# A change to a kernel

A Trainium2 kernel in raw Bass. Each change is traced through the code before it is run; then its result is given, and at the end why.

## The inputs

From the reference program:

~~~python
kernel_name = 'mk_flamingo_gated_d2_seqx_r8_aa52e5'
~~~

The reference program's inputs, by name, type and shape:

~~~text
x: float32 [32, 128, 128]
ctx_1024: float32 [32, 77, 128]
mask_BxSxS2_ik1: int32 [32, 128, 77]
mask_BxS2_bf0: bool [32, 77]
g_xattn: float32 [2]
g_ffn: float32 [2]
L0_xattn_Wq: float32 [128, 128]
L0_xattn_bq: float32 [128]
L0_xattn_Wk: float32 [128, 128]
L0_xattn_bk: float32 [128]
L0_xattn_Wv: float32 [128, 128]
L0_xattn_bv: float32 [128]
L0_xattn_ln_gamma: float32 [128]
L0_xattn_ln_beta: float32 [128]
L0_ffn_up: float32 [8, 256, 128]
L0_ffn_gate: float32 [8, 256, 128]
L0_ffn_down: float32 [8, 128, 256]
L0_ffn_router: float32 [8, 128]
L0_ffn_w_up_s: float32 [256, 128]
L0_ffn_w_gate_s: float32 [256, 128]
L0_ffn_w_down_s: float32 [128, 256]
L1_xattn_Wq: float32 [128, 128]
L1_xattn_bq: float32 [128]
L1_xattn_Wk: float32 [128, 128]
L1_xattn_bk: float32 [128]
L1_xattn_Wv: float32 [128, 128]
L1_xattn_bv: float32 [128]
L1_xattn_Wo: float32 [128, 128]
L1_xattn_bo: float32 [128]
L1_xattn_logit_scale: float32 [16]
L1_xattn_bias_table: float32 [257, 16]
L1_ffn_tile_sigs: float32 [8, 128]
L1_ffn_W: float32 [8, 128, 128]
L1_ffn_b: float32 [8, 128]
~~~

## The kernel

This version passes the check below. Parts that the changes do not touch are left out, as marked.

~~~python
from contextlib import ExitStack
import concourse.bass as bass
import numpy as np
from concourse import mybir
F32 = mybir.dt.float32
BF16 = mybir.dt.bfloat16
I32 = mybir.dt.int32
U32 = mybir.dt.uint32
U8 = mybir.dt.uint8
ALU = mybir.AluOpType
ACT = mybir.ActivationFunctionType
AX = mybir.AxisListType
B, S, D = 32, 128, 128
SK = 77
E, H = 8, 256
HC = H // 128
NH, HD = 16, 8
HG = 4
NCH = NH // HG
T = 8
NTILE = 40
SLOTS = NTILE * 128
SPARE = 512
AHEAD = 1
TILES, UP, DOWN = 4, 1, 4
TURNS = (NTILE + DOWN) // TILES
PAIR = 2
NG = B // PAIR
EPS = 1e-5
NEG = -3.0e38
PADDED = -(2.0 ** 100)
C_IDENT = 0
C_TRI = C_IDENT + 128
C_HEAD = C_TRI + 128
C_RANK = C_HEAD + HG
C_SEG = C_RANK + E
C_TILE = C_SEG + E * B
C_ROW = C_TILE + NTILE
C_SPARE = C_ROW + B
C_END = C_SPARE + 4
def constants():
    c = np.zeros((128, C_END), np.float32)
    p = np.arange(128)
    c[:, C_IDENT:C_TRI] = np.eye(128)
    c[:, C_TRI:C_HEAD] = p[:, None] < p[None, :]
    c[:, C_HEAD:C_RANK] = p[:, None] // HD % HG == np.arange(HG)[None, :]
    c[:, C_RANK:C_SEG] = E - np.arange(E)
    c[:, C_SEG:C_TILE] = np.arange(E * B) % B != 0
    c[:, C_TILE:C_ROW] = 128 * np.arange(NTILE)
    c[:, C_ROW:C_SPARE] = SPARE + 128 * np.arange(B)[None, :] + p[:, None]
    r = 4 * p[:, None] + np.arange(4)[None, :]
    c[:, C_SPARE:C_END] = r % SPARE
    return c
def wait(eng, sem, value):
    if isinstance(value, int) and value <= 0:
        return
    eng.wait_ge(sem, value)
def apart(eng, started):
    eng.wait_ge(started, 1)
def pipeline(eng, n, stages, ways=2, begin=None):
    first = min(lag for _, lag in stages)
    stages = [(stage, lag - first) for stage, lag in stages]
    span = max(lag for _, lag in stages)
    head = -(-(span + ways) // ways)
    tail = -(-(n + span) // ways)
    def turn(i):
        if begin:
            begin(i)
        for u in range(ways):
            for stage, lag in stages:
                item = ways * i + u - lag
                if isinstance(item, int) and not 0 <= item < n:
                    continue
                stage(item, (u - lag) % ways)
    for i in range(head):
        turn(i)
    with eng.Fori(head, n // ways) as i:
        turn(i)
    for i in range(n // ways, tail):
        turn(i)
def landed(eng, sems, item, way):
    eng.wait_ge(sems[way], 16 // len(sems) * (item - way) + 16)
def free(eng, sems, item, way):
    if not (isinstance(item, int) and item < len(sems)):
        eng.wait_ge(sems[way], 16 // len(sems) * (item - way))
def phase(f):
    def run(nc, *rest):
        with ExitStack() as own:
            def sb(name, shape, dt=F32):
                return own.enter_context(nc.sbuf_tensor(name, shape, dt))
            f(nc, sb, *rest)
    return run
def build(nc, a, out):
    with ExitStack() as ctx:
        def sb(name, shape, dt=F32):
            return ctx.enter_context(nc.sbuf_tensor(name, shape, dt))
        def sem(name):
            return ctx.enter_context(nc.semaphore(name))
        def sems(stem, names):
            return {n: sem(f"{stem}_{n}") for n in names.split()}
        banks = ctx.enter_context(nc.psum_tensor("bank", [128, 8, 512], F32))
        bank = [banks[:, i, :] for i in range(8)]
        sorted_x = nc.dram_tensor("sorted_x", (SLOTS, D + 1), F32).ap()
        routed = nc.dram_tensor("routed", (SPARE + B * S, D), F32).ap()
        wide_qk = nc.dram_tensor("wide_qk", (NH, S, SK), F32).ap()
        X = sb("X", [128, B, D])
        LG = sb("LG", [128, B, E])
        XN = sb("XN", [128, B, D + 1])
        XNT = sb("XNT", [128, B, S])
        K1T = sb("K1T", [128, B, SK])
        V1 = sb("V1", [SK, B, D])
        stats0 = sb("stats0", [128, B, 6])
        nmean0 = sb("nmean0", [128, B])
        nb0 = sb("nb0", [128, B])
        var0 = sb("var0", [128, B])
        rstd0 = sb("rstd0", [128, B])
        cst = sb("cst", [128, C_END])
        ident = cst[:, C_IDENT:C_TRI]
        tri = cst[:, C_TRI:C_HEAD]
        headmask = cst[:, C_HEAD:C_RANK]
        rankrow = cst[:, C_RANK:C_SEG]
        segments = cst[:, C_SEG:C_TILE]
        tilestart = cst[0:1, C_TILE:C_ROW]
        ones = sb("ones", [128, 128])
        onesb = sb("onesb", [128, 128], BF16)
        zeros = sb("zeros", [128, PAIR])
        blank = sb("blank", [128, 4, D + 1])
        power = sb("power", [128, B])
        eps = sb("eps", [128, 1])
        minus = sb("minus", [128, 1])
        gates = sb("gates", [128, 4])
        tg = sb("tg", [128, 4])
        wqT = sb("wqT", [128, D])
        wkT = sb("wkT", [128, D])
        wqk = sb("wqk", [128, D])
        cols = sb("cols", [128, 8])
        m0 = sb("m0", [128, 1])
        uq = sb("uq", [128, 1])
        c0 = sb("c0", [1, 1])
        wv01 = sb("wv01", [128, 2 * D])
        bv01 = sb("bv01", [SK, 2 * D])
        gain = sb("gain", [128, D])
        shift = sb("shift", [128, D])
        wk1 = sb("wk1", [128, D])
        wq1 = sb("wq1", [128, D])
        wo1 = sb("wo1", [128, D])
        bo1 = sb("bo1", [128, D])
        router = sb("router", [128, E])
        qscale = sb("qscale", [128, 1])
        qbias = sb("qbias", [128, 1])
        wgs = sb("wgs", [128, H])
        wus = sb("wus", [128, H])
        wds = sb("wds", [128, HC, D])
        wgu = sb("wgu", [128, E, 2 * H])
        wdn = sb("wdn", [128, E, HC * D])
        sgn = sb("sgn", [128, T])
        w2 = sb("w2", [128, T, D])
        b2 = sb("b2", [T, D])
        biasQ = sb("biasQ", [128, NH, SK])
        padR = sb("padR", [128, B, SK], BF16)
        nmax = sb("nmax", [128, B])
        slot = sb("slot", [128, B], U32)
        turn_experts = sb("turn_experts", [1, TURNS], I32)
        s_w = sem("s_w")
        s_late = sem("s_late")
        s_x = [sem(f"s_x{q}") for q in range(4)]
        s_zero = sem("s_zero")
        s_set = sem("s_set")
        s_pe0 = sem("s_pe0")
        s_act0 = sem("s_act0")
        s_dve0 = sem("s_dve0")
        s_pool0 = sem("s_pool0")
        s_stat = sem("s_stat")
        s_var = sem("s_var")
        s_window = sem("s_window")
        s_bias = sem("s_bias")
        padRi = sb("padRi", [1, B * SK], U8)
        row = lambda v: v.rearrange("(o n) -> o n", o=1)
        column = lambda v: v.rearrange("(n o) -> n o", o=1)
        early = [
            (wqT[:, :], a["wqT0"]), (wkT[:, :], a["wkT0"]),
            (cols[:, 0:1], column(a["bq0"])), (cols[:, 1:2], column(a["bk0"])),
            (cols[:, 2:3], column(a["bq1"])), (cols[:, 3:4], column(a["bk1"])),
            (cols[:, 4:5], column(a["logit_scale"])),
            (gates[:, 0:2], row(a["g_xattn"]).to_broadcast([128, 2])),
            (gates[:, 2:4], row(a["g_ffn"]).to_broadcast([128, 2])),
            (wv01[:, 0:D], a["wv0"]), (wv01[:, D:2 * D], a["wv1"]),
            (bv01[:, 0:D], row(a["bv0"]).to_broadcast([SK, D])),
            (bv01[:, D:2 * D], row(a["bv1"]).to_broadcast([SK, D])),
            (gain[:, :], row(a["gamma"]).to_broadcast([128, D])),
            (shift[:, :], row(a["beta"]).to_broadcast([128, D])),
            (wk1[:, :], a["wk1"]), (router[:, :], a["router"]), (cst[:, :], a["cst"]),
        ]
        late = [
            (bo1[:, :], row(a["bo1"]).to_broadcast([128, D])),
            (wq1[:, :], a["wq1"]), (wo1[:, :], a["wo1"]),
            (wgs[:, :], a["wgs"]), (wus[:, :], a["wus"]),
            (wds[:, :, :], a["wds"]),
            (padRi[:, :], row(a["pad"])),
            (sgn[:, :], a["sigs"]), (w2[:, :, :], a["w2"]), (b2[:, :], a["b2"]),
        ]
        n_late = len(late) + 2 * NG
        QB = B // 4
        with nc.Block() as block:
            @block.sync
            def _(sp):
                for q in range(4):
                    sp.dma_start(X[:, QB * q:QB * q + QB, :],
                                 a["x"][QB * q:QB * q + QB].rearrange("b s d -> s b d")).then_inc(s_x[q], 16)
                sp.wait_ge(s_w, 16 * len(early))
                sp.dma_start(wide_qk, bass.AP(tensor=a["table"].tensor, offset=128,
                                              ap=[[a["table"].shape[1], NH], [-1, 128], [1, SK]])).then_inc(s_window, 16)
                for dst, src in late:
                    sp.dma_start(dst, src).then_inc(s_late, 16)
            @block.gpsimd
            def _(pool):
                nc.gpsimd.memset(padR[:, :, :], 0.0)
                for q in range(4):
                    k = slice(QB * q, QB * q + QB)
                    pool.wait_ge(s_var, q + 1)
                    nc.gpsimd.tensor_tensor(rstd0[:, k], var0[:, k], power[:, 0:QB], ALU.pow).then_inc(s_pool0, 1)
                    pool.wait_ge(s_pool0, 2 * q + 1)
                    nc.gpsimd.tensor_tensor(nb0[:, k], nmean0[:, k], rstd0[:, k], ALU.mult).then_inc(s_pool0, 1)
            @block.scalar
            def _(act):
                for dst, src in early:
                    act.dma_start(dst, src).then_inc(s_w, 16)
                act.wait_ge(s_w, 16 * len(early))
                nc.scalar.activation(tg[:, :], gates[:, :], ACT.Tanh).then_inc(s_act0, 1)
                nc.scalar.activation(qscale[:, :], cols[:, 4:5], ACT.Exp).then_inc(s_act0, 1)
                act.wait_ge(s_pe0, 1)
                nc.scalar.activation(wqk[:, :], bank[0][:, 0:D], ACT.Copy).then_inc(s_act0, 1)
                nc.scalar.activation(m0[:, :], bank[0][:, D:D + 1], ACT.Copy, scale=D ** -0.5).then_inc(s_act0, 1)
                nc.scalar.activation(uq[:, :], bank[0][:, D + 1:D + 2], ACT.Copy).then_inc(s_act0, 1)
                nc.scalar.activation(c0[:, :], bank[0][0:1, D + 2:D + 3], ACT.Copy, scale=D ** -0.5).then_inc(s_act0, 1)
            @block.tensor
            def _(pe):
                pe.wait_ge(s_w, 16 * len(early))
                nc.tensor.matmul(bank[0][:, 0:D], wkT[:, :], wqT[:, :], start=True, stop=True)
                nc.tensor.matmul(bank[0][:, D:D + 1], wqT[:, :], cols[:, 1:2], start=True, stop=True)
                nc.tensor.matmul(bank[0][:, D + 1:D + 2], wkT[:, :], cols[:, 0:1], start=True, stop=True)
                nc.tensor.matmul(bank[0][0:1, D + 2:D + 3], cols[:, 0:1], cols[:, 1:2],
                                 start=True, stop=True).then_inc(s_pe0, 1)
            @block.vector
            def _(dve):
                nc.vector.memset(blank[:, :, :], 0.0).then_inc(s_set, 1)
                nc.vector.memset(zeros[:, :], 0.0)
                nc.vector.memset(minus[:, :], -1.0)
                nc.vector.memset(ones[:, :], 1.0)
                nc.vector.memset(onesb[:, :], 1.0)
                nc.vector.memset(power[:, :], -0.5).then_inc(s_set, 1)
                nc.vector.memset(eps[:, :], EPS).then_inc(s_set, 1)
                step = [0]
                def then(ins):
                    step[0] += 1
                    ins.then_inc(s_stat, 1)
                    dve.wait_ge(s_stat, step[0])
                for q in range(4):
                    k = slice(QB * q, QB * q + QB)
                    var, mean = var0[:, k], nmean0[:, k]
                    me, mo = stats0[:, k, 1], stats0[:, k, 4]
                    dve.wait_ge(s_x[q], 16)
                    for b in range(QB * q, QB * q + QB):
                        last = nc.vector.bn_stats(stats0[:, b, :], X[:, b, :])
                    then(last)
                    then(nc.vector.tensor_tensor(var, me, mo, ALU.subtract))
                    then(nc.vector.scalar_tensor_tensor(out=var, in0=var, scalar=D / 4.0, in1=var,
                                                        op0=ALU.mult, op1=ALU.mult))
                    then(nc.vector.tensor_tensor(mean, stats0[:, k, 2], stats0[:, k, 5], ALU.add))
                    then(nc.vector.tensor_tensor(var, var, mean, ALU.add))
                    then(nc.vector.tensor_tensor(mean, me, mo, ALU.add))
                    then(nc.vector.tensor_scalar(mean, mean, -0.5, None, ALU.mult))
                    nc.vector.tensor_scalar(var, var, 1.0 / D, EPS, ALU.mult, ALU.add).then_inc(s_var, 1)
                dve.wait_ge(s_w, 16 * len(early))
                dve.wait_ge(s_set, 1)
                nc.vector.tensor_copy(blank[:, :, D], cst[:, C_SPARE:C_END])
                dve.wait_ge(s_act0, 2)
                for t in (gain, shift):
                    nc.vector.tensor_scalar(t[:, :], t[:, :], tg[:, 0:1], None, ALU.mult)
                nc.vector.tensor_scalar(qscale[:, :], qscale[:, :], 4.0, HD ** -0.5, ALU.min, ALU.mult).then_inc(s_dve0, 1)
                dve.wait_ge(s_dve0, 1)
                nc.vector.tensor_tensor(qbias[:, :], cols[:, 2:3], qscale[:, :], ALU.mult)
                rows = cst[:, C_ROW:C_SPARE].rearrange("p (b o) -> p b o", o=1)
                nc.vector.tensor_copy(XN[:, :, D:D + 1], rows).then_inc(s_dve0, 1)
        attend_0(nc, sem, sems, bank, a, locals())
        route(nc, sem, sems, bank, locals())
# ... lines 287 to 289 left out
def attend_0(nc, sb, sem, sems, bank, a, m):
    X, XN, XNT, K1T, V1, LG = (m[k] for k in ("X", "XN", "XNT", "K1T", "V1", "LG"))
    nb0, rstd0, power, ident, ones, zeros = (m[k] for k in ("nb0", "rstd0", "power", "ident", "ones", "zeros"))
    wqk, m0, uq, c0, wk1, cols = (m[k] for k in ("wqk", "m0", "uq", "c0", "wk1", "cols"))
# ... lines 294 to 296 left out
    PK = PAIR * SK
# ... lines 298 to 300 left out
    M = [sb(f"M{u}", [128, PK]) for u in two]
# ... lines 302 to 306 left out
    P = [sb(f"P{u}", [128, PAIR, SK]) for u in two]
    PT = [sb(f"PT{u}", [SK, PAIR, S]) for u in two]
# ... lines 309 to 324 left out
    U = bU[:, 0:PAIR * (D + 1)].rearrange("p (b d) -> p b d", b=PAIR)
# ... lines 326 to 329 left out
    with nc.Block() as block:
        @block.sync
        def _(sp):
            def load(g, u):
                wait(sp, s["kv_m"], g - 1)
                sp.dma_start(ctxT[u][:, :], a["ctxT"][:, bass.ds(g, 1), :].rearrange("p g k -> p (g k)")).then_inc(l_ctx[u], 16)
                wait(sp, s["mb"], g - 1)
                sp.dma_start(mask[u][:, :, :], a["mask"][:, bass.ds(PAIR * g, PAIR), :]).then_inc(l_mask[u], 16)
            def weights(g, u):
                for dst, src in ((m["wgu"], a["wgu"]), (m["wdn"], a["wdn"])):
                    parts = lambda v: v.rearrange("p e h -> p (e h)").rearrange("p (g h) -> p g h", g=NG)
                    sp.dma_start(parts(dst[:, :, :])[:, bass.ds(g, 1), :], parts(src)[:, bass.ds(g, 1), :]).then_inc(m["s_late"], 16)
            pipeline(sp, NG, [(load, 0), (weights, 0)])
# ... lines 343 to 377 left out
                    last = nc.tensor.transpose(bPT[0:SK, b * 128:b * 128 + 128], P[u][:, b, :], ident)
                last.then_inc(s["pT"], 1)
            def weigh(g, u):
                pe.wait_ge(s["pTs"], g + 1)
                pe.wait_ge(s["vev"], g + 1)
                wait(pe, s["t1"], g)
                for b in range(PAIR):
                    last = nc.tensor.matmul(U[:, b, :], PT[u][:, b, :], V0[u][:, b, :], start=True, stop=True)
                last.then_inc(s["u"], 1)
            def norm1_T(g, u):
                pe.wait_ge(s["xn1"], g + 1)
                wait(pe, s["xT2s"], g)
                for b in range(PAIR):
                    last = nc.tensor.transpose(bT2[:, b * 128:b * 128 + 128], xn1[u][:, b, :], ident)
                last.then_inc(s["xT2"], 1)
            def logits(g, u):
                pe.wait_ge(s["xT2s"], g + 1)
                wait(pe, s["lgs"], g)
                for b in range(PAIR):
                    last = nc.tensor.matmul(bLG[:, b * E:b * E + E], xn1T[u][:, b, :], router[:, :], start=True, stop=True)
                last.then_inc(s["lg"], 1)
            pipeline(pe, NG, [
                (project, 1), (norm_T, 0), (logits, 6), (probs_T, 2), (norm1_T, 5), (scores, 1), (weigh, 2)])
        @block.scalar
        def _(act):
            def exps(g, u):
                act.wait_ge(s["mx"], g + 1)
                wait(act, s["pT"], g - 1)
                for b in range(PAIR):
                    last = nc.scalar.activation(P[u][:, b, :], sm[u][:, b, :], ACT.Exp, bias=nmax[:, bass.ds(PAIR * g + b, 1)])
                last.then_inc(s["ex"], 1)
            def norm_T(g, u):
                act.wait_ge(s["xT"], g + 1)
                wait(act, s["sc"], g - 1)
                nc.scalar.activation(xnT[u][:, :, :].rearrange("p b s -> p (b s)"), bXT[:, 0:PAIR * S],
                                     ACT.Copy).then_inc(s["xnT"], 1)
            def probs_T(g, u):
                act.wait_ge(s["pT"], g + 1)
                wait(act, s["u"], g - 1)
                nc.scalar.activation(PT[u][:, :, :].rearrange("p b s -> p (b s)"), bPT[0:SK, 0:PAIR * S],
                                     ACT.Copy).then_inc(s["pTs"], 1)
            def keys(g, u):
                act.wait_ge(s["kv_m"], g + 1)
                wait(act, s["sc"], g - 1)
                nc.scalar.activation(M[u][:, :], bMK[:, 0:PK], ACT.Identity, bias=m0[:, 0:1], scale=D ** -0.5)
                nc.scalar.activation(K1T[:, bass.ds(PAIR * g, PAIR), :], bMK[:, PK:2 * PK].rearrange("p (b k) -> p b k", b=PAIR),
                                     ACT.Identity, bias=cols[:, 3:4])
                nc.scalar.activation(crow[u][:, :], bMK[0:1, 2 * PK:3 * PK], ACT.Identity, bias=c0[:, 0:1],
                                     scale=D ** -0.5).then_inc(s["mev"], 1)
            def norm1_T(g, u):
                act.wait_ge(s["xT2"], g + 1)
                wait(act, s["lg"], g - 1)
                src = bT2[:, 0:PAIR * S].rearrange("p (b s) -> p b s", b=PAIR)
                nc.scalar.activation(xn1T[u][:, :, :], src, ACT.Copy)
                nc.scalar.activation(XNT[:, bass.ds(PAIR * g, PAIR), :], src, ACT.Copy).then_inc(s["xT2s"], 1)
            def logits(g, u):
                act.wait_ge(s["lg"], g + 1)
                nc.scalar.activation(LG[:, bass.ds(PAIR * g, PAIR), :], bLG[:, 0:PAIR * E].rearrange("p (b e) -> p b e", b=PAIR),
                                     ACT.Copy).then_inc(s["lgs"], 1)
            def norm(g, u):
                wait(act, s["xT"], g - 1)
                for b in range(PAIR):
                    i = PAIR * g + b
                    last = nc.scalar.activation(xn[u][:, b:b + 1, :], X[:, bass.ds(i, 1), :], ACT.Identity,
                                                bias=nb0[:, bass.ds(i, 1)], scale=rstd0[:, bass.ds(i, 1)])
                last.then_inc(s["xn"], 1)
            def norm1(g, u):
                act.wait_ge(s["nb"], g + 1)
                wait(act, s["xT2"], g - 1)
                wait(act, s["xn1c"], g - 1)
                for b in range(PAIR):
                    last = nc.scalar.activation(xn1[u][:, b:b + 1, :], X[:, bass.ds(PAIR * g + b, 1), :], ACT.Identity,
                                                bias=nb1[u][:, b:b + 1], scale=r1[u][:, b:b + 1])
                last.then_inc(s["xn1"], 1)
            pipeline(act, NG, [
                (probs_T, 3), (logits, 7), (norm1_T, 6), (norm, 0), (exps, 2), (norm1, 5), (keys, 1),
                (norm_T, 0)])
        @block.vector
        def _(dve):
            for u in two:
                last = nc.vector.memset(V0[u][:, :, D:D + 1], 1.0)
            last.then_inc(s["set"], 1)
            def mask_bias(g, u):
                landed(dve, l_mask, g, u)
                wait(dve, s["sm"], g - 1)
                nc.vector.tensor_scalar(mbias[u][:, :, :], mask[u][:, :, :], 0.0, NEG, ALU.is_equal,
                                        ALU.mult).then_inc(s["mb"], 1)
            def masked(g, u):
                dve.wait_ge(s["sc"], g + 1)
                dve.wait_ge(s["mb"], g + 1)
                wait(dve, s["ex"], g - 1)
                flat = lambda t: t.rearrange("p b k -> p (b k)")
                nc.vector.tensor_tensor(flat(sm[u][:, :, :]), flat(mbias[u][:, :, :]), bS[:, 0:PK], ALU.add).then_inc(s["sm"], 1)
                dve.wait_ge(s["sm"], g + 1)
                nc.vector.tensor_reduce(nmax[:, bass.ds(PAIR * g, PAIR)], sm[u][:, :, :], AX.X, ALU.max, negate=True).then_inc(s["mx"], 1)
            def values(g, u):
                dve.wait_ge(s["kv_v"], g + 1)
                wait(dve, s["u"], g - 1)
                src = bV[0:SK, :].rearrange("p (b l d) -> p b l d", b=PAIR, l=2)
                bv = bv01[:, :].rearrange("p (l d) -> p l d", l=2)
                for layer, dst in ((0, V0[u][:, :, 0:D]), (1, V1[:, bass.ds(PAIR * g, PAIR), :])):
                    last = nc.vector.tensor_tensor(dst, src[:, :, layer, :],
                                                   bv[:, layer:layer + 1, :].to_broadcast([SK, PAIR, D]), ALU.add)
                last.then_inc(s["vev"], 1)
            def attend_stats(g, u):
                dve.wait_ge(s["u"], g + 1)
                wait(dve, s["vru"], g - 1)
                wait(dve, s["x1"], g - 1)
                for b in range(PAIR):
                    last = nc.vector.bn_stats(st[u][:, b, :], U[:, b, 0:D])
                last.then_inc(s["ust"], 1)
                nc.vector.tensor_scalar(es[u][:, :], U[:, :, D], EPS ** 0.5, None, ALU.mult)
                apart(dve, started)
                dve.wait_ge(s["ust"], g + 1)
                for b in range(PAIR):
                    last = nc.vector.bn_aggr(mv[u][:, b, :], st[u][:, b, :])
                last.then_inc(s["umv"], 1)
                dve.wait_ge(s["umv"], g + 1)
                for b in range(PAIR):
                    last = nc.vector.scalar_tensor_tensor(out=t1[u][:, b, :], in0=U[:, b, 0:D], scalar=mv[u][:, b, 0:1],
                                                          in1=gain[:, :], op0=ALU.subtract, op1=ALU.mult)
                last.then_inc(s["t1"], 1)
            def residual(g, u):
                dve.wait_ge(s["vru"], g + 1)
                dve.wait_ge(s["xb"], g + 1)
                dve.wait_ge(s["t1"], g + 1)
                wait(dve, s["nb"], g - 1)
                for b in range(PAIR):
                    last = nc.vector.scalar_tensor_tensor(out=X[:, bass.ds(PAIR * g + b, 1), :], in0=t1[u][:, b:b + 1, :],
                                                          scalar=ru[u][:, b:b + 1], in1=xb[u][:, b:b + 1, :],
                                                          op0=ALU.mult, op1=ALU.add)
                last.then_inc(s["x1"], 1)
                apart(dve, started)
                dve.wait_ge(s["x1"], g + 1)
                for b in range(PAIR):
                    last = nc.vector.bn_stats(st1[u][:, b, :], X[:, bass.ds(PAIR * g + b, 1), :])
                last.then_inc(s["xst"], 1)
                apart(dve, started)
                dve.wait_ge(s["xst"], g + 1)
                for b in range(PAIR):
                    last = nc.vector.bn_aggr(mv1[u][:, b, :], st1[u][:, b, :])
                last.then_inc(s["xmv"], 1)
            pipeline(dve, NG, [
                (values, 1), (residual, 3), (masked, 1), (attend_stats, 2), (mask_bias, 0)])
        @block.gpsimd
        def _(pool):
            def shifted(g, u):
                wait(pool, s["x1"], g - 1)
                nc.gpsimd.tensor_tensor(xb[u][:, :, :], X[:, bass.ds(PAIR * g, PAIR), :],
                                        shift[:, :].rearrange("p (o d) -> p o d", o=1).to_broadcast([128, PAIR, D]),
                                        ALU.add).then_inc(s["xb"], 1)
            def inv_std1(g, u):
                pool.wait_ge(s["xmv"], g + 1)
                wait(pool, s["xn1"], g - 1)
                nc.gpsimd.tensor_tensor(v1e[u][:, :], mv1[u][:, :, 1], eps[:, 0:1].to_broadcast([128, PAIR]), ALU.add).then_inc(s["vx"], 1)
                pool.wait_ge(s["vx"], g + 1)
                nc.gpsimd.tensor_tensor(r1[u][:, :], v1e[u][:, :], power[:, 0:PAIR], ALU.pow).then_inc(s["r1"], 1)
                pool.wait_ge(s["r1"], g + 1)
                nc.gpsimd.tensor_tensor(mr[u][:, :], mv1[u][:, :, 0], r1[u][:, :], ALU.mult).then_inc(s["mr"], 1)
                pool.wait_ge(s["mr"], g + 1)
                nc.gpsimd.tensor_tensor(nb1[u][:, :], zeros[:, 0:PAIR], mr[u][:, :], ALU.subtract).then_inc(s["nb"], 1)
            def keep(g, u):
                pool.wait_ge(s["xn1"], g + 1)
                nc.gpsimd.tensor_copy(XN[:, bass.ds(PAIR * g, PAIR), 0:D], xn1[u][:, :, :]).then_inc(s["xn1c"], 1)
            def inv_std0(g, u):
                pool.wait_ge(s["umv"], g + 1)
                wait(pool, s["x1"], g - 1)
                nc.gpsimd.tensor_tensor(vr[u][:, :], es[u][:, :], es[u][:, :], ALU.mult).then_inc(s["ves"], 1)
                pool.wait_ge(s["ves"], g + 1)
                nc.gpsimd.tensor_tensor(vr[u][:, :], vr[u][:, :], mv[u][:, :, 1], ALU.add).then_inc(s["uvr"], 1)
                pool.wait_ge(s["uvr"], g + 1)
                nc.gpsimd.tensor_tensor(ru[u][:, :], vr[u][:, :], power[:, 0:PAIR], ALU.pow).then_inc(s["vru"], 1)
            pipeline(pool, NG, [
                (keep, 4), (shifted, 0), (inv_std1, 2), (inv_std0, 1)])
@phase
def route(nc, sb, sem, sems, bank, m):
    X, XN, XNT, LG, ones, tri = (m[k] for k in ("X", "XN", "XNT", "LG", "ones", "tri"))
    wdn, tg, sgn, s_late, n_late = (m[k] for k in ("wdn", "tg", "sgn", "s_late", "n_late"))
    rankrow, segments, tilestart = (m[k] for k in ("rankrow", "segments", "tilestart"))
    slot, turn_experts, sorted_x = (m[k] for k in ("slot", "turn_experts", "sorted_x"))
    wgs, wus, wds = (m[k] for k in ("wgs", "wus", "wds"))
    best = sb("best", [128, B])
    cand = sb("cand", [128, B, E])
    OH = sb("OH", [128, B, E])
    counts = sb("counts", [128, E, B])
    upto = sb("upto", [128, E, B])
    padi = sb("padi", [128, E], I32)
    pad = sb("pad", [128, E])
    ends = sb("ends", [128, E])
    where = sb("where", [128, B, E])
    slotf = sb("slotf", [128, B])
    past = sb("past", [1, NTILE, E])
    tef = sb("tef", [1, DOWN + NTILE + 2 * TILES])
    packed = sb("packed", [1, TURNS])
    sg = [sb(f"sg{c}", [128, 512]) for c in range(HC)]
    hT = [[sb(f"hT{u}{c}", [128, 512]) for c in range(HC)] for u in range(2)]
    s_r = sem("r_step")
    s_rank = sem("r_rank")
    s_gate = sem("r_gate")
    s_slot = sem("r_slot")
    s_scat = sem("r_scat")
    s = sems("f", "hid silu hT down add")
    NC = B * S // 512
    bank_of = [(bank[0], bank[1]), (bank[2], bank[3])]
    bRank, bCount = bank[6], bank[7]
    with nc.Block() as block:
        @block.sync
        def _(sp):
            for q in range(SLOTS // 512):
                sp.dma_start(sorted_x[512 * q:512 * q + 512].rearrange("(p r) d -> p (r d)", p=128),
                             m["blank"][:, :, :].rearrange("p r d -> p (r d)")).then_inc(m["s_zero"], 16)
            sp.wait_ge(m["s_window"], 16)
            sp.dma_start(m["biasQ"][:, :, :], m["wide_qk"].rearrange("h q k -> q h k")).then_inc(m["s_bias"], 16)
        @block.gpsimd
        def _(pool):
            pool.wait_ge(m["s_zero"], 16 * (SLOTS // 512))
            pool.wait_ge(s_slot, 1)
            for b in range(B):
                if b >= AHEAD:
                    pool.wait_ge(s_scat, 16 * (b - AHEAD + 1))
                nc.gpsimd.indirect_dma_start(sorted_x, bass.IndirectOffsetOnAxis(ap=slot[:, b:b + 1], axis=0),
                                             XN[:, b, :], None).then_inc(s_scat, 16)
            pool.wait_ge(s_scat, 16 * B)
        @block.tensor
        def _(pe):
            pe.wait_ge(s_late, 16 * n_late)
            pe.wait_ge(s_gate, 1)
            flat = OH[:, :, :].rearrange("p b e -> p (b e)")
            def ranks():
                pe.wait_ge(s_r, 5)
                nc.tensor.matmul(bRank[:, 0:B * E], tri, flat, start=True, stop=True)
                nc.tensor.matmul(bCount[:, 0:B * E], ones[:, :], flat, start=True, stop=True).then_inc(s_rank, 1)
            def hidden(c, u):
                for k in range(HC):
                    gate, up = bank_of[k]
                    wait(pe, s["hT"], HC * (c - 1) + k + 1)
                    x = XNT[:, bass.ds(4 * c, 4), :]
                    nc.tensor.matmul(gate[:, :], wgs[:, k * 128:k * 128 + 128], x, start=True, stop=True)
                    nc.tensor.matmul(up[:, :], wus[:, k * 128:k * 128 + 128], x, start=True, stop=True).then_inc(s["hid"], 1)
            def down(c, u):
                pe.wait_ge(s["hT"], HC * c + HC)
                wait(pe, s["add"], c - 1)
                for t in range(4):
                    for k in range(HC):
                        last = nc.tensor.matmul(bank[4 + u][:, t * 128:t * 128 + 128], hT[u][k][:, t * 128:t * 128 + 128],
                                                wds[:, k, :], start=(k == 0), stop=(k == HC - 1))
                last.then_inc(s["down"], 1)
            def ranks_once(c, u):
                if isinstance(c, int) and c == 0:
                    ranks()
            pipeline(pe, NC, [(hidden, 0), (ranks_once, 0), (down, 1)])
        @block.scalar
        def _(act):
            def silu(c, u):
                for k in range(HC):
                    act.wait_ge(s["hid"], HC * c + k + 1)
                    wait(act, s["hT"], HC * (c - 1) + k + 1)
                    nc.scalar.activation(sg[k][:, :], bank_of[k][0][:, :], ACT.Silu).then_inc(s["silu"], 1)
            pipeline(act, NC, [(silu, 0)])
            act.wait_ge(s_late, 16 * n_late)
            nc.scalar.activation(sgn[:, :], sgn[:, :], ACT.Sign)
        @block.vector
        def _(dve):
            step = [0]
            def then(ins):
                step[0] += 1
                ins.then_inc(s_r, 1)
                dve.wait_ge(s_r, step[0])
            routed_yet = [False]
            def product(c, u):
                if isinstance(c, int) and c == 0 and routed_yet[0]:
                    return
                for k in range(HC):
                    dve.wait_ge(s["silu"], HC * c + k + 1)
                    wait(dve, s["down"], c - 1)
                    nc.vector.tensor_tensor(hT[u][k][:, :], sg[k][:, :], bank_of[k][1][:, :], ALU.mult).then_inc(s["hT"], 1)
            wide = lambda t: t.rearrange("p (b o) -> p b o", o=1).to_broadcast([128, B, E])
            dve.wait_ge(s_late, 16 * n_late)
            nc.vector.tensor_scalar(wds[:, :, :], wds[:, :, :], tg[:, 2:3], None, ALU.mult).then_inc(s_gate, 1)
            then(nc.vector.tensor_reduce(best[:, :], LG[:, :, :], AX.X, ALU.max))
            then(nc.vector.tensor_tensor(cand[:, :, :], LG[:, :, :], wide(best[:, :]), ALU.is_equal))
            then(nc.vector.tensor_tensor(cand[:, :, :], cand[:, :, :],
                                         rankrow.rearrange("p (o e) -> p o e", o=1).to_broadcast([128, B, E]), ALU.mult))
            then(nc.vector.tensor_reduce(best[:, :], cand[:, :, :], AX.X, ALU.max))
            then(nc.vector.tensor_tensor(OH[:, :, :], cand[:, :, :], wide(best[:, :]), ALU.is_equal))
            product(0, 0)
            routed_yet[0] = True
            nc.vector.tensor_scalar(wdn[:], wdn[:], tg[:, 2:3], None, ALU.mult)
            dve.wait_ge(s_rank, 1)
            then(nc.vector.tensor_copy(counts[:, :, :], bCount[:, 0:B * E].rearrange("p (b e) -> p e b", e=E)))
            then(nc.vector.tensor_tensor_scan(upto[:, :, :].rearrange("p e b -> p (e b)"), segments,
                                              counts[:, :, :].rearrange("p e b -> p (e b)"), 0.0, ALU.mult, ALU.add))
            then(nc.vector.tensor_scalar(padi[:, :], upto[:, :, B - 1], 127.0, None, ALU.add))
            then(nc.vector.tensor_scalar(padi[:, :], padi[:, :], 7, 7, ALU.arith_shift_right, ALU.logical_shift_left))
            then(nc.vector.tensor_copy(pad[:, :], padi[:, :]))
            then(nc.vector.tensor_tensor_scan(ends[:, :], ones[:, 0:E], pad[:, :], 0.0, ALU.mult, ALU.add))
            then(nc.vector.tensor_tensor(pad[:, :], ends[:, :], pad[:, :], ALU.subtract))
            then(nc.vector.tensor_tensor(upto[:, :, :], upto[:, :, :], counts[:, :, :], ALU.subtract))
            then(nc.vector.tensor_tensor(upto[:, :, :], upto[:, :, :],
                                         pad[:, :].rearrange("p (e o) -> p e o", o=1).to_broadcast([128, E, B]), ALU.add))
            then(nc.vector.tensor_tensor(where[:, :, :], bRank[:, 0:B * E].rearrange("p (b e) -> p b e", e=E),
                                         upto[:, :, :].rearrange("p e b -> p b e"), ALU.add))
            then(nc.vector.tensor_tensor(where[:, :, :], where[:, :, :], OH[:, :, :], ALU.mult))
            then(nc.vector.tensor_reduce(slotf[:, :], where[:, :, :], AX.X, ALU.add))
            nc.vector.tensor_copy(slot[:, :], slotf[:, :]).then_inc(s_slot, 1)
            then(nc.vector.tensor_tensor(past[:, :, :], tilestart.rearrange("p (t o) -> p t o", o=1).to_broadcast([1, NTILE, E]),
                                         ends[0:1, :].rearrange("p (o e) -> p o e", o=1).to_broadcast([1, NTILE, E]), ALU.is_ge))
            then(nc.vector.memset(tef[:, :], 0.0))
            own = tef[:, DOWN:DOWN + NTILE]
            then(nc.vector.tensor_reduce(own, past[:, :, :], AX.X, ALU.add))
            then(nc.vector.tensor_scalar(own, own, float(E - 1), None, ALU.min))
            every = lambda first: tef[:, DOWN + first:DOWN + first + TILES * TURNS].rearrange("p (i u) -> p i u", u=TILES)[:, :, 0]
            firsts = [k - UP for k in range(TILES)] + [k - DOWN for k in range(TILES)]
            then(nc.vector.tensor_copy(packed[:, :], every(firsts[-1])))
            for first in firsts[-2:0:-1]:
                then(nc.vector.scalar_tensor_tensor(out=packed[:, :], in0=packed[:, :], scalar=float(E), in1=every(first),
                                                    op0=ALU.mult, op1=ALU.add))
            then(nc.vector.scalar_tensor_tensor(out=turn_experts[:, :], in0=packed[:, :], scalar=float(E), in1=every(firsts[0]),
                                                op0=ALU.mult, op1=ALU.add))
            def add(c, u):
                dve.wait_ge(s["down"], c + 1)
                x = X[:, bass.ds(4 * c, 4), :]
                nc.vector.tensor_tensor(x, x, bank[4 + u][:, :].rearrange("p (b d) -> p b d", b=4), ALU.add).then_inc(s["add"], 1)
            pipeline(dve, NC, [(product, 0), (add, 1)])
            dve.wait_ge(m["s_bias"], 16)
@phase
def experts(nc, sb, sem, sems, bank, m):
    ident, turn_experts, sorted_x, routed = (m[k] for k in ("ident", "turn_experts", "sorted_x", "routed"))
    wgu, wdn = m["wgu"], m["wdn"]
    wo1, bo1, w2, b2, tg, padR, padRi = (m[k] for k in ("wo1", "bo1", "w2", "b2", "tg", "padR", "padRi"))
    two, WAYS = range(2), 4
    xs = [sb(f"xs{u}", [128, D]) for u in two]
    targets = sb("targets", [128, NTILE])
    targets_i = sb("targets_i", [128, NTILE], U32)
    izero = sb("izero", [128, 1], U32)
    to = [sb(f"to{w}", [128, 1], U32) for w in range(WAYS)]
    xsT = [sb(f"xsT{u}", [128, 128]) for u in two]
    act_g = [sb(f"actg{u}", [128, H]) for u in two]
    hid = [sb(f"hid{u}", [128, H]) for u in two]
    hidT = [sb(f"hidT{u}", [128, HC, 128]) for u in two]
    ys = [sb(f"ys{w}", [128, D]) for w in range(WAYS)]
    l_x = [sem(f"e_x{u}") for u in two]
    l_targets = sem("e_targets")
    st_y = [sem(f"e_y{w}") for w in range(WAYS)]
    s = sems("e", "set to xT xTs h silu hid hT hTs y ys")
    bX, bH, bHT, bY = bank[0:2], bank[2:4], bank[4:6], bank[6:8]
    rows = lambda t, i, k: t.rearrange("(t p) d -> t p d", p=128)[bass.ds(i, 1), :, k].rearrange("o p d -> (o p) d")
    with nc.Block() as block:
        @block.sync
        def _(sp):
            def load(t, u):
                wait(sp, s["xT"], t - 1)
                sp.dma_start(xs[u][:, :], rows(sorted_x, t, slice(0, D))).then_inc(l_x[u], 16)
            pipeline(sp, NTILE, [(load, 0)])
        @block.gpsimd
        def _(pool):
            def store(t, w):
                pool.wait_ge(s["ys"], t + 1)
                free(pool, st_y, t, w)
                nc.gpsimd.tensor_tensor(to[w][:, :], targets_i[:, bass.ds(t, 1)], izero[:, :], ALU.add).then_inc(s["to"], 1)
                apart(pool, m["s_set"])
                pool.wait_ge(s["to"], t + 1)
                nc.gpsimd.indirect_dma_start(routed, bass.IndirectOffsetOnAxis(ap=to[w][:, 0:1], axis=0),
                                             ys[w][:, :], None).then_inc(st_y[w], 16)
            pool.wait_ge(s["set"], 2)
            pipeline(pool, NTILE, [(store, 0)], WAYS)
            for w in range(WAYS):
                pool.wait_ge(st_y[w], 16 * NTILE // WAYS)
        @block.tensor
        def _(pe):
            def rows_T(t, w):
                u = w % 2
                landed(pe, l_x, t, u)
                wait(pe, s["xTs"], t - 1)
                nc.tensor.transpose(bX[u][:, 0:128], xs[u][:, :], ident).then_inc(s["xT"], 1)
            now = [None]
            def lookup(i):
                now[0] = nc.tensor.value_load(turn_experts[0:1, bass.ds(i, 1)], min_val=0, max_val=E ** (2 * TILES) - 1)
            def expert(place):
                return ((now[0] >> (3 * place)) & (E - 1)).with_bounds(min_val=0, max_val=E - 1)
            def up(t, w):
                u = w % 2
                pe.wait_ge(s["xTs"], t + 1)
                wait(pe, s["hid"], t - 1)
                e = expert((w + UP) % TILES)
                nc.tensor.matmul(bH[u][:, :], xsT[u][:, :], wgu[:, bass.ds(e, 1), :], start=True, stop=True).then_inc(s["h"], 1)
            def hidden_T(t, w):
                u = w % 2
                pe.wait_ge(s["hid"], t + 1)
                wait(pe, s["hTs"], t - 1)
                for k in range(HC):
                    last = nc.tensor.transpose(bHT[u][:, k * 128:k * 128 + 128], hid[u][:, k * 128:k * 128 + 128], ident)
                last.then_inc(s["hT"], 1)
            def down(t, w):
                u = w % 2
                pe.wait_ge(s["hTs"], t + 1)
                wait(pe, s["ys"], t - 1)
                e = expert(TILES + (w + DOWN) % TILES)
                for k in range(HC):
                    last = nc.tensor.matmul(bY[u][:, 0:D], hidT[u][:, k, :], wdn[:, bass.ds(e, 1), k * D:(k + 1) * D],
                                            start=(k == 0), stop=(k == HC - 1))
                last.then_inc(s["y"], 1)
            pipeline(pe, NTILE, [
                (rows_T, 0), (down, DOWN), (hidden_T, 3), (up, UP)], TILES, begin=lookup)
        @block.scalar
        def _(act):
            with nc.allow_non_contiguous_dma(reason="one number of each row"):
                act.dma_start(targets[:, :], sorted_x.rearrange("(t p) d -> p t d", p=128)[:, :, D]).then_inc(l_targets, 16)
            def rows_T(t, u):
                act.wait_ge(s["xT"], t + 1)
                wait(act, s["h"], t - 1)
                nc.scalar.activation(xsT[u][:, :], bX[u][:, 0:128], ACT.Copy).then_inc(s["xTs"], 1)
            def silu(t, u):
                act.wait_ge(s["h"], t + 1)
                wait(act, s["hid"], t - 1)
                nc.scalar.activation(act_g[u][:, :], bH[u][:, 0:H], ACT.Silu).then_inc(s["silu"], 1)
            def hidden_T(t, u):
                act.wait_ge(s["hT"], t + 1)
                wait(act, s["y"], t - 1)
                nc.scalar.activation(hidT[u][:, :, :].rearrange("p k t -> p (k t)"), bHT[u][:, 0:H], ACT.Copy).then_inc(s["hTs"], 1)
            pipeline(act, NTILE, [(rows_T, 0), (hidden_T, 3), (silu, 1)])
        @block.vector
        def _(dve):
            def product(t, w):
                u = w % 2
                dve.wait_ge(s["silu"], t + 1)
                wait(dve, s["hT"], t - 1)
                nc.vector.tensor_tensor(hid[u][:, :], act_g[u][:, :], bH[u][:, H:2 * H], ALU.mult).then_inc(s["hid"], 1)
            nc.vector.memset(izero[:, :], 0).then_inc(s["set"], 1)
            for t, g in ((wo1, 1), (bo1, 1), (w2, 3)):
                nc.vector.tensor_scalar(t[:], t[:], tg[:, g:g + 1], None, ALU.mult)
            nc.vector.tensor_scalar(b2[:, :], b2[:, :], tg[0:T, 3:4], None, ALU.mult)
            nc.vector.tensor_scalar(padR[0:1, :, :].rearrange("p b k -> p (b k)"), padRi[:, :], PADDED, None, ALU.mult)
            dve.wait_ge(l_targets, 16)
            nc.vector.tensor_copy(targets_i[:, :], targets[:, :]).then_inc(s["set"], 1)
            def result(t, w):
                u = w % 2
                dve.wait_ge(s["y"], t + 1)
                free(dve, st_y, t, w)
                nc.vector.tensor_copy(ys[w][:, :], bY[u][:, 0:D]).then_inc(s["ys"], 1)
            pipeline(dve, NTILE, [(result, 2), (product, 0)], WAYS)
@phase
def attend_1(nc, sb, sem, sems, bank, out, m):
# ... lines 821 to 836 left out
    QT = [sb(f"QT{u}", [128, S]) for u in two]
    KB = [sb(f"KB{u}", [128, HG, SK]) for u in two]
    VP = [sb(f"VP{u}", [SK, NH, 32]) for u in two]
    nmax, dead = m["nmax"], sb("dead", [128, B])
    y = [sb(f"y{u}", [128, D]) for u in two]
    SC = [sb(f"SC{u}", [128, NH, SK]) for u in two]
    top = [sb(f"top{u}", [128, NH]) for u in two]
    low = [sb(f"low{u}", [128, NH]) for u in two]
    PT = [sb(f"PRT{u}", [SK, HG * S]) for u in two]
    OS = [sb(f"OS{u}", [128, NCH, S]) for u in two]
    rden = [sb(f"rden{u}", [128, NCH, HG]) for u in two]
    AO = [sb(f"AO{u}", [128, D]) for u in two]
    AOT = [sb(f"AOT{u}", [128, S]) for u in two]
# ... lines 850 to 859 left out
    OH = [sb(f"OH{u}", [128, T]) for u in two]
    OHT = [sb(f"OHT{u}", [T, S]) for u in two]
# ... lines 862 to 867 left out
    HT = T // 2
    NHF = 2
    HH = NH // NHF
# ... lines 871 to 874 left out
    N = NCH
    with nc.Block() as block:
# ... lines 877 to 883 left out
            def queries(b, u):
                pe.wait_ge(s["xTs"], b + 1)
                nc.tensor.matmul(bA[:, 0:128], wq1[:, :], xn2T[u][:, :], start=True, stop=True).then_inc(s["q"], 1)
# ... lines 887 to 925 left out
            def mixed_T(b, u):
                pe.wait_ge(s["ao"], b + 1)
                nc.tensor.transpose(bB[:, 0:128], AO[u][:, :], ident).then_inc(s["aT"], 1)
            def project(b, u):
                pe.wait_ge(s["aTs"], b + 1)
                nc.tensor.matmul(bB[:, 0:128], AOT[u][:, :], wo1[:, :], start=True, stop=True).then_inc(s["y"], 1)
# ... lines 932 to 935 left out
            def signature(b, u):
                pe.wait_ge(s["zTs"], b + 1)
                nc.tensor.matmul(bF[:, 0:T], xn3T[u][:, :], sgn[:, :], start=True, stop=True).then_inc(s["sg"], 1)
# ... lines 939 to 958 left out
        def _(act):
            def norm_T(b, u):
                act.wait_ge(s["xT"], b + 1)
                wait(act, s["q"], b - 1)
                nc.scalar.activation(xn2T[u][:, :], bA[:, 0:128], ACT.Copy).then_inc(s["xTs"], 1)
            def queries(b, u):
                act.wait_ge(s["q"], b + 1)
                wait(act, s["sc"], N * (b - 1))
                nc.scalar.activation(QT[u][:, :], bA[:, 0:128], ACT.Identity, bias=qbias[:, 0:1],
                                     scale=qscale[:, 0:1]).then_inc(s["qs"], 1)
            def exps(h):
                def stage(b, u):
                    act.wait_ge(s["lo"], 1 * b + h + 1)
                    for head in range(h * HH, (h + 1) * HH):
                        last = nc.scalar.activation(SC[u][:, head, :], SC[u][:, head, :], ACT.Exp, bias=low[u][:, head:head + 1])
                    last.then_inc(s["ex"], 1)
                return stage
            def probs_T(c):
                def stage(b, u):
                    act.wait_ge(s["pT"], N * b + c + 1)
                    wait(act, s["pv"], N * b + c - 1)
                    nc.scalar.activation(PT[c % 2][:, :], bP[c % 2][0:SK, :], ACT.Copy if c * HG < HH else ACT.Exp).then_inc(s["pTs"], 1)
                return stage
            def norm2(b, u):
                act.wait_ge(s["nb2"], b + 1)
                wait(act, s["xT"], b - 1)
                nc.scalar.activation(xn2[u][:, :], x2[u][:, :], ACT.Identity, bias=nb2[u][:, 0:1],
                                     scale=r2[u][:, 0:1]).then_inc(s["xn2"], 1)
            def norm3(b, u):
                act.wait_ge(s["nb3"], b + 1)
                wait(act, s["zT"], b - 1)
                nc.scalar.activation(xn3[u][:, :], x3[u][:, :], ACT.Identity, bias=nb3[u][:, 0:1],
                                     scale=r3[u][:, 0:1]).then_inc(s["xn3"], 1)
            def heads(b, u):
                act.wait_ge(s["pv"], N * (b + 1))
                wait(act, s["oT"], b - 1)
                nc.scalar.activation(OS[u][:, :, :].rearrange("p c s -> p (c s)"), bO[:, :], ACT.Copy).then_inc(s["os"], 1)
            def mixed_T(b, u):
                act.wait_ge(s["aT"], b + 1)
                wait(act, s["y"], b - 1)
                nc.scalar.activation(AOT[u][:, :], bB[:, 0:128], ACT.Copy).then_inc(s["aTs"], 1)
            def norm3_T(b, u):
                act.wait_ge(s["zT"], b + 1)
                wait(act, s["f"], 2 * (b - 1))
                nc.scalar.activation(xn3T[u][:, :], bF[:, 0:128], ACT.Copy).then_inc(s["zTs"], 1)
            def choice_T(b, u):
                act.wait_ge(s["hT"], b + 1)
                wait(act, s["fb"], b - 1)
                nc.scalar.activation(OHT[u][:, :], bF[0:T, 0:128], ACT.Copy).then_inc(s["hTs"], 1)
            pipeline(act, B, [
                (probs_T(0), 2), (norm2, 0), (norm3_T, 4), (probs_T(1), 2), (mixed_T, 3), (norm_T, 0),
                (probs_T(2), 2), (choice_T, 4), (probs_T(3), 2), (exps(0), 1), (heads, 2), (queries, 0),
                (norm3, 3)])
        @block.vector
        def _(dve):
# ... lines 1014 to 1044 left out
            def lower(h):
                def stage(b, u):
                    dve.wait_ge(s["mx"], NHF * b + h + 1)
                    k = slice(h * HH, (h + 1) * HH)
                    nc.vector.tensor_scalar(low[u][:, k], top[u][:, k], -1.0, None, ALU.mult).then_inc(s["lo"], 1)
                return stage
            def subtract(h):
# ... lines 1052 to 1079 left out
            def choose(b, u):
# ... lines 1081 to 1090 left out
                dve.wait_ge(s["am"], n + 3)
                nc.vector.tensor_scalar(OH[u][:, :], t[:, 1, :], t[:, 2, 0:1], None, ALU.is_equal).then_inc(s["oh"], 1)
            def pick(k):
                def stage(b, u):
# ... lines 1095 to 1112 left out
        def _(pool):
            pool.wait_ge(s["set"], 1)
            def keys(b, u):
                wait(pool, s["sc"], N * (b - 1))
                nc.gpsimd.tensor_tensor(KB[u][:, :, :], K1T[:, bass.ds(b, 1), :].to_broadcast([128, HG, SK]),
                                        headmask.rearrange("p (h o) -> p h o", o=1).to_broadcast([128, HG, SK]),
                                        ALU.mult).then_inc(s["kb"], 1)
            def values(b, u):
                wait(pool, s["pv"], N * (b - 1))
                nc.gpsimd.tensor_copy(VP[u][:, :, 0:HD],
                                      V1[:, bass.ds(b, 1), :].rearrange("k o (h d) -> k (o h) d", h=NH)).then_inc(s["vp"], 1)
            def stream(b, u):
                wait(pool, s["xn2"], b - 1)
                wait(pool, s["x2b"], b - 1)
                landed(pool, l_y, b, u)
                one = lambda t: t[u][:, :].rearrange("p (o d) -> p o d", o=1)
                nc.gpsimd.tensor_tensor(one(x2), X[:, bass.ds(b, 1), :], one(y), ALU.add).then_inc(s["x2"], 1)
            def with_bias(b, u):
                pool.wait_ge(s["x2"], b + 1)
                wait(pool, s["x3"], b - 1)
                nc.gpsimd.tensor_tensor(x2b[u][:, :], x2[u][:, :], bo1[:, :], ALU.add).then_inc(s["x2b"], 1)
            def inv_std(x):
                mv, ve, nm, r, nb, ready, mid, done, shift, used = x
                def stage(b, u):
                    pool.wait_ge(s[ready], b + 1)
                    wait(pool, s[used], b - 1)
                    nc.gpsimd.tensor_tensor(ve[u][:, :], mv[u][:, 1:2], eps[:, :], ALU.add).then_inc(s[mid], 1)
                    nc.gpsimd.tensor_tensor(nm[u][:, :], mv[u][:, 0:1], minus[:, :], ALU.mult).then_inc(s[mid], 1)
                    pool.wait_ge(s[mid], 2 * b + 2)
                    nc.gpsimd.tensor_tensor(r[u][:, :], ve[u][:, :], power[:, 0:1], ALU.pow).then_inc(s[done], 1)
                    pool.wait_ge(s[done], b + 1)
                    nc.gpsimd.tensor_tensor(nb[u][:, :], nm[u][:, :], r[u][:, :], ALU.mult).then_inc(s[shift], 1)
                return stage
            inv2 = inv_std((mv2, v2e, nm2, r2, nb2, "mv2", "v2", "r2", "nb2", "xn2"))
            inv3 = inv_std((mv3, v3e, nm3, r3, nb3, "mv3", "v3", "r3", "nb3", "xn3"))
            def total(b, u):
                pool.wait_ge(s["pk"], 2 * b + 2)
                nc.gpsimd.tensor_tensor(sum4[u][:, :, :], picked[u][:, 0:4, :], picked[u][:, 4:8, :], ALU.add).then_inc(s["s4"], 1)
                pool.wait_ge(s["s4"], b + 1)
                nc.gpsimd.tensor_tensor(sum4[u][:, 0:2, :], sum4[u][:, 0:2, :], sum4[u][:, 2:4, :], ALU.add).then_inc(s["s2"], 1)
                pool.wait_ge(s["s2"], b + 1)
                nc.gpsimd.tensor_tensor(sum4[u][:, 0, :], sum4[u][:, 0, :], sum4[u][:, 1, :], ALU.add).then_inc(s["s1"], 1)
                pool.wait_ge(s["s1"], b + 1)
                pool.wait_ge(s["x3b"], b + 1)
                free(pool, st_o, b, u)
                nc.gpsimd.tensor_tensor(res[u][:, :], sum4[u][:, 0, :], x3b[u][:, :], ALU.add).then_inc(s["res"], 1)
            pipeline(pool, B, [
                (inv2, 1), (values, 2), (total, 6), (keys, 1), (with_bias, 2), (stream, 0), (inv3, 4)])
        @block.sync
        def _(sp):
            def load(b, u):
                wait(sp, s["x2"], b - 1)
                sp.dma_start(y[u][:, :], routed[SPARE:SPARE + B * S].rearrange("(b p) d -> b p d", b=B)[bass.ds(b, 1)]
                             .rearrange("o p d -> (o p) d")).then_inc(l_y[u], 16)
            def store(b, u):
                sp.wait_ge(s["res"], b + 1)
                sp.dma_start(out[bass.ds(b, 1)].rearrange("o s d -> (o s) d"), res[u][:, :]).then_inc(st_o[u], 16)
            pipeline(sp, B, [(load, 0), (store, 8)])
            for u in two:
                sp.wait_ge(st_o[u], 8 * B)
def kernel(**inputs):
    import concourse.bacc as _bacc
    from concourse.bass_utils import run_bass_kernel_spmd as _run
    def i(name):
        return np.asarray(inputs[name])
# ... lines 1178 to 1200 left out
    for name, v in arrays.items():
        feed[f"in_{name}"] = np.ascontiguousarray(v)
        aps[name] = nc.dram_tensor(f"in_{name}", v.shape, mybir.dt.from_np(v.dtype), kind="ExternalInput").ap()
    out = nc.dram_tensor("out_0", (B, S, D), F32, kind="ExternalOutput").ap()
# ... lines 1205 to 1207 left out
~~~

## The check

Each version is built for the chip and then run in the instruction-level simulator with its race detector on. The run must end, and the outputs must be finite and agree with the reference within bounds. A version can fail by a data race, a semaphore race, a deadlock, NaN or inf, wrong values, a read of memory that it has not written, or a refusal by the build. The simulator fills memory that was never written with NaN and refuses most reads of bytes that still belong to an earlier tile.

## Change 1, to the kernel above

~~~diff
--- before.py
+++ after.py
@@ -21,7 +21,7 @@
 NTILE = 40
 SLOTS = NTILE * 128
 SPARE = 512
-AHEAD = 1
+AHEAD = 2
 TILES, UP, DOWN = 4, 1, 4
 TURNS = (NTILE + DOWN) // TILES
 PAIR = 2
~~~

### Trace

1. The diff has one hunk: `AHEAD = 1` becomes `AHEAD = 2`. The printed code uses the name only in `route`, in the gpsimd block: `if b >= AHEAD:` and `pool.wait_ge(s_scat, 16 * (b - AHEAD + 1))`. Involved are semaphore `s_scat`, the DRAM tensor `sorted_x`, and the SBUF sources `slot[:, b:b + 1]` and `XN[:, b, :]`. No shape, bank or tile size changes.

2. The loop before the change. At b=0 there is no wait, and scatter 0 is issued. At b=1 the wait is for 16, with only scatter 0 issued. At b=16 the wait is for 256 with sixteen scatters issued, and at b=31 it is for 496 with 31 issued. Each wait asks for everything issued so far, so at most one scatter is in flight.

3. The loop after the change. At b=0 and b=1 there is no wait, so scatters 0 and 1 are both issued. At b=2 the wait is for 16 × 1 = 16 with 32 increments promised. At b=3 it is for 32 with 48 promised. At b=16 it is for 240 with 256 promised, and at b=31 it is for 480 with 496 promised. The closing `pool.wait_ge(s_scat, 16 * B)` asks for 512 with 512 promised.

4. Could the loop hang? Every wait asks for less than or exactly what has been issued before it, and nothing clears `s_scat`. All thresholds are reached, so this closes.

5. Do two scatters in flight write the same bytes of `sorted_x`? The rows come from `slot`, which is the rank within a column by `tri`, plus the count of earlier columns with the same expert, plus the padded start of that expert. For one expert, column b starts where column b-1 stopped, because `upto` is reduced by `counts` before the start is added. Different experts lie in disjoint padded segments. All 4096 slots are therefore distinct, and at most 4096 + 8 × 127 = 5112 slots are spanned, under `SLOTS` = 5120. Scatters 0 and 1 touch disjoint rows.

6. Do the scatters meet the blank fill? `pool.wait_ge(m["s_zero"], 16 * (SLOTS // 512))` is 160 for ten fills, the whole total. The fills have landed first.

7. Are the sources stable? `slot` is written once, before `s_slot` rises. `XN` gets its columns in `attend_0`'s `keep` and the last column in the first block, and nothing printed in `route` writes it. No source buffer is reused, so the relaxed pacing endangers no SBUF byte.

8. Is the result read too early? The reads of `sorted_x` are in `experts`, in a later block, after the 512 wait. That total includes all 32 scatters, so the data should be right.

9. Which increments can satisfy the wait for 16 at b=2? Both outstanding DMAs carry `.then_inc(s_scat, 16)`. The Trainium skill's DMA page says each participating engine posts its own +1, and that when two DMAs in flight share a semaphore, an intermediate threshold can be passed before the earlier one has fully landed. Ten increments from scatter 0 and six from scatter 1 meet 16. So can different mixtures at b=3 for 32, and so on up to b=31 for 480.

10. Does one issuing queue remove the ambiguity? The same page says DMAs through the same engine or queue are not ordered in write completion, and nothing orders the 16 engines among themselves. Between issue of scatter 0 and scatter 1 no wait remains, so pool program order only gives issue order. The ambiguity stands.

11. Comparison with other semaphores. `s_w`, `s_late` and `s_zero` gather many DMAs, but their waits ask for the complete total, which only one set of increments can meet. `st_y` in `experts` uses one semaphore per way: `free` at t=4 waits for 16 on `st_y[0]`, where only store 0 has been issued. Thus those multiple stores in flight do not share an intermediate count. The changed loop does.

12. Weighing: deadlock, overlap of rows, early reads and source reuse all close. The left-out lines do not print another increment of `s_scat`, which is local to `route`. The fault that remains is present at every b from 2 to 31: a wait that increments from different unordered scatters can meet. It should be met first at b=2 as a semaphore race, although the values would probably come out right. The remaining chance of passing rests on the simulator treating completions of one queue as ordered.

Verdict before the run: it fails with a semaphore race (chance of passing: 15 in 100).

### Result

The version failed with a semaphore race.

~~~text
SemaphoreRace: Pool (I-1867) waits for semaphore $160 r_scat >= 16, which can be met by Pool (I-1861) (incremented it to 16) and also by Pool (I-1864) (incremented it to 32): on hardware the wait may pass after either.
~~~

## Trying a fix

Step 9 found this: I-1867's wait for `r_scat >= 16`, at b=2, can be met by increments of scatter 0 (I-1861) or scatter 1 (I-1864). A repair can give each scatter in flight its own semaphore, so `s_scat` becomes `AHEAD` semaphores taken by turn.

~~~diff
--- before.py
+++ after.py
@@ -576,5 +576,5 @@
     s_gate = sem("r_gate")
     s_slot = sem("r_slot")
-    s_scat = sem("r_scat")
+    s_scat = [sem(f"r_scat{w}") for w in range(AHEAD)]
     s = sems("f", "hid silu hT down add")
     NC = B * S // 512
@@ -595,8 +595,9 @@
             for b in range(B):
                 if b >= AHEAD:
-                    pool.wait_ge(s_scat, 16 * (b - AHEAD + 1))
+                    pool.wait_ge(s_scat[b % AHEAD], 16 * (b // AHEAD))
                 nc.gpsimd.indirect_dma_start(sorted_x, bass.IndirectOffsetOnAxis(ap=slot[:, b:b + 1], axis=0),
-                                             XN[:, b, :], None).then_inc(s_scat, 16)
-            pool.wait_ge(s_scat, 16 * B)
+                                             XN[:, b, :], None).then_inc(s_scat[b % AHEAD], 16)
+            for w in range(AHEAD):
+                pool.wait_ge(s_scat[w], 16 * B // AHEAD)
         @block.tensor
         def _(pe):
~~~

At b=2 the wait is for 16 on semaphore 0, which only scatter 0 has raised; at b=31 it is for 240 on semaphore 1 after fifteen scatters. Each wait counts all issued on its semaphore, and both close at 256. One more semaphore is needed, with about 75 likely after number 160, so 256 should suffice. Two scatters in flight might be flagged as a data race, but rows are distinct and `store` in `experts` already keeps scatters in flight. Chance of passing: 90 in 100.

The patched version passed the check.

The run confirms that one semaphore per scatter in flight clears the race, and that two scatters in flight give right values in the simulator; the patched version was not run on a chip. The patch cures the fault and gives up no part of `AHEAD = 2`. The forecast's "about 75 likely after number 160" guesses in part at left-out lines of `attend_1`; the pass shows only that the count fits. No other printed place needs mending.

## Why change 1 failed

The rule that decides the case is on the Trainium skill's DMA page: two DMAs in flight that share a semaphore can fill an intermediate count together. With `AHEAD = 1`, each wait asked for everything issued, so it was unambiguous.

On a chip the early pass is real, but the printed code hangs no data on it. The slots are distinct, `XN` and `slot` are not rewritten in `route`, and the failing version's last wait still asks for all 512. The outputs would likely be unharmed (not run).

The trace in hindsight. The forecast was right. Step 9 decided it, and step 10 rightly refused to take one issuing queue as an order of completion. Recounted: 16, 32, 240 and 480 for the waits, 512 at the end, 160 for the fill and 5112 slots at most all hold. The result settles the doubt left in step 12, since the checker does not treat the increments of these two scatters on `s_scat` as ordered by the Pool queue. Steps 5 to 8, that the data are safe, are not tested by this failure; the pass of the patched version, which also has two scatters in flight, agrees with them. Step 12 relied on `s_scat` being local to `route`, which the printed `sem("r_scat")` supports.

To carry over. When a change lets more DMAs run ahead on one semaphore, compare each wait's threshold with the total that can have been issued on that semaphore by then, by any engine. If the threshold is lower, increments of different DMAs can meet it, unless the increments that it does not count are ordered after those that it counts. One semaphore for each in-flight slot, waited on before the slot is used again, keeps the threshold equal to the total.
